# A change to a kernel

A Trainium2 kernel in Tile. Each change is traced through the code before it is run; then its result is given, and at the end why.

## The inputs

From the reference program:

~~~python
kernel_name = 'mk_adj_resnorm_d2_adj_512_8be6e3'
def setup_inputs(seed: int = 0):
    np.random.seed(seed)
    _w = jnp.asarray
    def _rec_inputs():
        import jax
        import jax.numpy as jnp
        _gk = jax.random.key(seed)
        x = -0.001547 + 1.001 * jax.random.normal(jax.random.fold_in(_gk, 1), (128, 128, 512), jnp.float32)
        _w = (1.0 + jnp.arange(128, dtype=jnp.float32)) ** -0.5
        _w = _w / _w.mean()
        _pij = jnp.clip(0.125 * _w[:, None] * _w[None, :], 0.0, 1.0)
        _a = jax.random.uniform(jax.random.fold_in(_gk, 2), (128, 128)) < _pij
        _a = jnp.logical_or(_a, jnp.swapaxes(_a, -1, -2))
        _a = jnp.logical_or(_a, jnp.eye(128, dtype=bool))
        _af = _a.astype(jnp.float32)
        _af = _af * jax.random.uniform(jax.random.fold_in(_gk, 3), (128, 128), jnp.float32, 0.05, 0.237401)
        adj = _af
        return x, adj
    x, adj = _rec_inputs()
    def _L0_gnn_setup():
        import jax, jax.numpy as jnp
        import numpy as np
        key = jax.random.key(seed)
        k1, k2, k3, k4 = jax.random.split(key, 4)
        B, D, N = (4, 128, 512)
        scale = 1.0 / np.sqrt(2 * D)
        x = jax.random.normal(k1, (B, D, N), dtype=jnp.float32)
        W1 = jax.random.normal(k2, (D, D), dtype=jnp.float32) * scale
        W2 = jax.random.normal(k3, (D, D), dtype=jnp.float32) * scale
        b = jax.random.normal(k4, (D,), dtype=jnp.float32) * scale
        return {'x': x, 'W1': W1, 'W2': W2, 'b': b}
    _L0_gnn_all = _L0_gnn_setup()
    _L0_gnn_in = {k: v for k, v in _L0_gnn_all.items() if k in ('b', )}
    del _L0_gnn_all
    def _L1_gnn_setup():
        import jax, jax.numpy as jnp
        import numpy as np
        B, N, D, H = (16, 1025, 512, 8)
        LN_EPS = 1e-05
        def _make_mask(key, n):
            n_proto = n - 1
            adj = jax.random.bernoulli(key, 0.03, (n_proto, n_proto)).astype(jnp.float32)
            adj = jnp.clip(adj + adj.T + jnp.eye(n_proto, dtype=jnp.float32), 0.0, 1.0)
            mask = jnp.zeros((n, n), dtype=jnp.float32)
            mask = mask.at[0, :].set(1.0).at[:, 0].set(1.0)
            mask = mask.at[1:, 1:].set(adj)
            return mask
        key = jax.random.key(seed)
        ks = jax.random.split(key, 7)
        s = 1.0 / np.sqrt(D)
        return {'x': jax.random.normal(ks[0], (B, N, D), dtype=jnp.float32), 'w_qkv': jax.random.uniform(ks[1], (D, 3 * D), dtype=jnp.float32, minval=-s, maxval=s), 'w_proj': jax.random.uniform(ks[2], (D, D), dtype=jnp.float32, minval=-s, maxval=s), 'b_proj': jnp.zeros((D,), dtype=jnp.float32), 'ln_gamma': jnp.ones((D,), dtype=jnp.float32), 'ln_beta': jnp.zeros((D,), dtype=jnp.float32), 'attn_mask': _make_mask(ks[3], N)}
    _L1_gnn_all = _L1_gnn_setup()
    _L1_gnn_in = {k: v for k, v in _L1_gnn_all.items() if k in ('w_qkv', 'w_proj', 'b_proj', 'ln_gamma', 'ln_beta', )}
    del _L1_gnn_all
    return {
        "x": x,
        "adj": adj,
        "L0_gnn_b": _L0_gnn_in["b"],
        "L1_gnn_w_qkv": _L1_gnn_in["w_qkv"],
        "L1_gnn_w_proj": _L1_gnn_in["w_proj"],
        "L1_gnn_b_proj": _L1_gnn_in["b_proj"],
        "L1_gnn_ln_gamma": _L1_gnn_in["ln_gamma"],
        "L1_gnn_ln_beta": _L1_gnn_in["ln_beta"],
    }
~~~

## The kernel

This version passes the check below.

~~~python
from contextlib import ExitStack
import concourse.bass as bass
import concourse.tile as tile
from concourse import mybir
from concourse.bass import ds, ts
from concourse.masks import make_identity
from concourse._compat import with_exitstack
F32 = mybir.dt.float32
AF = mybir.ActivationFunctionType
ALU = mybir.AluOpType
AX = mybir.AxisListType
@with_exitstack
def kernel_body(
    ctx: ExitStack,
    tc: tile.TileContext,
    x: bass.AP,
    adj: bass.AP,
    l0_b: bass.AP,
    w_qkv: bass.AP,
    w_proj: bass.AP,
    b_proj: bass.AP,
    ln_gamma: bass.AP,
    ln_beta: bass.AP,
    out: bass.AP,
):
    nc = tc.nc
    B, P, D = x.shape
    H = 8
    HD = D // H
    KC = D // P
    G = 4
    GT = G * P
    HT = GT // 2
    HE = D // 2
    NG = B // G
    NP = H // 2
    Q = 4
    QS = P // Q
    LA = 10
    EPS = 1e-5
    SCALE = HD ** -0.5
    const = ctx.enter_context(tc.tile_pool(name="const", bufs=1))
    sb = ctx.enter_context(tc.tile_pool(name="sb", bufs=1))
    small = ctx.enter_context(tc.tile_pool(name="small", bufs=4))
    dram = ctx.enter_context(tc.tile_pool(name="dram", bufs=3, space=bass.MemoryType.DRAM))
    psum = ctx.enter_context(tc.tile_pool(name="psum", bufs=1, space=bass.MemoryType.PSUM))
    pin = tc.keep_in_program_order
    def pe(*args, **kwargs):
        pin(nc.tensor.matmul(*args, **kwargs))
    def tt(eng, dst, a, b, op):
        pin(eng.tensor_tensor(dst, a, b, op))
    adj_sb = const.tile([P, P], F32, name="adj_sb")
    pin(nc.sync.dma_start(out=adj_sb, in_=adj))
    bias0 = const.tile([P, 1], F32, name="bias0")
    pin(nc.sync.dma_start(out=bias0, in_=l0_b.unsqueeze(1)))
    def broadcast(queue, name, src):
        t = const.tile([P, D], F32, name=name)
        pin(queue.dma_start(out=t, in_=src.partition_broadcast(P)))
        return t
    xs, pairs = {}, {}
    def load(q, *queues):
        tag, bufs = ("o", 3) if 2 <= q <= 4 else ("x", 2)
        pairs[q] = t = sb.tile([P, 2, D], F32, tag=tag, name=f"x_{q}", bufs=bufs)
        for j, queue in enumerate(queues):
            pin(queue.dma_start(out=t[:, j], in_=x[2 * q + j]))
        if not queues:
            pin(nc.sync.dma_start(out=t, in_=x[ds(2 * q, 2)].rearrange("j p d -> p j d")))
        for j in range(2):
            xs[2 * q + j] = t[:, j]
    def weight_load(w, src, col1, col2, cols, width):
        rows = src.rearrange("(d c p) e -> d p c e", d=2, p=P)
        for i, d, col in ((0, 0, col1), (3, 0, col2), (1, 1, col1), (2, 1, col2)):
            pin(
                nc.sync.dma_start(
                    out=w[:, i, :, ds(cols, width)], in_=rows[d, :, :, ds(col + cols, width)]
                )
            )
    def weight_sums(w, cols, width):
        t = w[:, :, :, ds(cols, width)]
        b11, b21, b22, b12 = (t[:, i] for i in range(4))
        tt(nc.gpsimd, t[:, 4], b12, b11, ALU.subtract)
        tt(nc.gpsimd, t[:, 6], b22, b12, ALU.subtract)
        tt(nc.gpsimd, t[:, 5], b22, t[:, 4], ALU.subtract)
        tt(nc.gpsimd, t[:, 3], b21, t[:, 5], ALU.subtract)
    WQK = [P, 7, 2, D]
    wqk = sb.tile(WQK, F32, tag="wqk", name="wqk")
    wv = const.tile([P, 7, 2, HE], F32, name="wv")
    wp = const.tile([P, 7, 2, HE], F32, name="wp")
    for q in range(2):
        load(q, nc.scalar, nc.sync)
    be_bc = broadcast(nc.scalar, "be_bc", ln_beta)
    weight_load(wqk, w_qkv, 0, D, 0, HE)
    load(2)
    weight_load(wqk, w_qkv, 0, D, HE, HE)
    load(3)
    ident = const.tile([P, P], F32, name="ident")
    make_identity(nc, ident)
    mhalf = const.tile([P, 1], F32, name="mhalf")
    pin(nc.gpsimd.memset(mhalf, -0.5))
    ones = const.tile([1, P], F32, name="ones")
    pin(nc.gpsimd.memset(ones, 1.0))
    adjT = const.tile([P, P], F32, name="adjT")
    pt0 = psum.tile([P, P], F32, tag="po", name="pt0")
    pin(nc.tensor.transpose(pt0, adj_sb, ident))
    pin(nc.vector.tensor_copy(adjT, pt0))
    mask = const.tile([P, P], F32, name="mask")
    pin(nc.vector.tensor_scalar(mask, adj_sb, 0.0, -3.0e38, ALU.is_equal, ALU.mult))
    class Unit:
        def __init__(self, name, lefts, mm, out):
            self.name, self.lefts, self.mm, self.out = name, lefts, mm, out
            self.banks, self.snaps = {}, {}
        def product(self, i):
            bank, first = {1: (1, True), 6: (1, False), 7: (1, False), 2: (2, True),
                           5: (3, True), 3: (3, False), 4: (4, True)}[i]
            if first:
                self.banks[bank] = psum.tile(
                    [P, 2, HT], F32, tag=f"b{bank}", name=f"b{bank}_{self.name}"
                )
            self.mm(self.banks[bank], i - 1, self.lefts[i], first)
        def snap(self, k):
            t = sb.tile([P, 2, HT], F32, tag=f"u{k}", name=f"u{k}_{self.name}")
            pin(nc.scalar.copy(t, self.banks[1]))
            self.snaps[k] = t
        def result(self, half, col):
            bank, k = {(0, 0): (2, 1), (0, 1): (3, 2), (1, 0): (4, 3), (1, 1): (3, 3)}[half, col]
            pin(
                nc.vector.tensor_tensor(
                    self.out[half, col], self.banks[bank], self.snaps[k], ALU.add
                )
            )
    def left_sums(name, a11, a12, a21, a22):
        s = [
            sb.tile([P, 2, HT], F32, tag=f"{name[0]}s{k}", name=f"s{k}_{name}") for k in range(1, 5)
        ]
        return dict(zip((1, 2, 3, 4, 5, 6, 7), (a11, a12, s[3], a22, s[0], s[1], s[2]))), (
            (s[0], a21, a22, ALU.add),
            (s[1], s[0], a11, ALU.subtract),
            (s[2], a11, a21, ALU.subtract),
            (s[3], a12, s[1], ALU.subtract),
        )
    def run_sums(sums, eng=None):
        for dst, a, b, op in sums:
            tt(eng or nc.gpsimd, dst, a, b, op)
    def weight_stationary(w, cols):
        def mm(bank, i, left, first):
            for k in range(2):
                for c in range(2):
                    pe(
                        bank[:, k],
                        lhsT=w[:, i, c, ds(cols + k * P, P)],
                        rhs=left[:, c],
                        start=first and k == 0 and c == 0,
                        stop=True,
                        skip_group_check=True,
                    )
        return mm
    def tokens_stationary(w):
        def mm(bank, i, left, first):
            for k in range(2):
                for c in range(2):
                    pe(
                        bank[:, k],
                        lhsT=left[:, c, ts(k, P)],
                        rhs=w[:, i, c],
                        start=first and k == 0 and c == 0,
                        stop=True,
                        skip_group_check=True,
                    )
        return mm
    NC = 6
    stat_of = {}
    def bn(src, mv, k):
        st = small.tile([P, 6], F32, tag="st", name=f"st_{k}_{mv.name}")
        pin(nc.vector.bn_stats(st, src))
        pin(nc.vector.bn_aggr(mv[:, k], st))
    def finish_stats(mv, keys):
        n = len(keys)
        if n == 0:
            return
        sh = small.tile([P, NC], F32, tag="sh", name=f"sh_{mv.name}")
        pin(nc.vector.tensor_scalar(sh[:, :n], mv[:, :n, 0], -1.0, None, ALU.mult))
        rs = small.tile([P, NC], F32, tag="rs", name=f"rs_{mv.name}")
        pin(nc.gpsimd.tensor_scalar(rs[:, :n], mv[:, :n, 1], EPS, None, ALU.add))
        tt(nc.gpsimd, rs[:, :n], rs[:, :n], mhalf.to_broadcast([P, n]), ALU.pow)
        tt(nc.gpsimd, sh[:, :n], sh[:, :n], rs[:, :n], ALU.mult)
        for k, key in enumerate(keys):
            stat_of[key] = rs[:, k : k + 1], sh[:, k : k + 1]
    def normalize(dst, src, key):
        rs, sh = stat_of.pop(key)
        pin(nc.scalar.activation(dst, src, AF.Identity, bias=sh, scale=rs))
    pas, rr, xts, x1T, spill = {}, {}, {}, {}, {}
    def l0_mm(f, tag="pa"):
        pas[f] = psum.tile([P, D], F32, tag=tag, name=f"pa_{f}")
        pe(pas[f], lhsT=adjT, rhs=xs[f], start=True, stop=True)
    def l0_max(f):
        amax = small.tile([P, 1], F32, tag="amax", name=f"amax_{f}")
        pin(nc.vector.tensor_reduce(amax, pas.pop(f), AX.X, ALU.max))
        rr[f] = small.tile([P, 1], F32, tag="r", name=f"r_{f}")
        pin(nc.vector.tensor_scalar(rr[f], amax, bias0, 0.0, ALU.add, ALU.max))
    def l0_add(f):
        pin(nc.scalar.activation(xs[f], xs[f], AF.Identity, bias=rr.pop(f)))
    def l0_norm(f):
        normalize(xs[f], xs[f], ("y", f))
    def x1T_tile(g):
        if g not in x1T:
            x1T[g] = sb.tile([P, 2, KC, 2, Q, QS], F32, tag="x1T", name=f"x1T_{g}", bufs=2)
        return x1T[g]
    def l0_transpose(q):
        xts[q] = sb.tile([P, Q, KC, 2, QS], F32, tag="xt", name=f"xt_{q}", bufs=2)
        for j in range(2):
            pin(
                nc.vector.transpose(
                    xts[q][:, :, :, j].rearrange("p q c b -> p c q b"),
                    xs[2 * q + j].rearrange("p (c q a) -> p c q a", c=KC, q=Q),
                )
            )
    def l0_transpose_pe(f):
        g, h, j = place(f)
        ps = psum.tile([P, KC, P], F32, tag=f"pss{j % 2}", name=f"pt_{f}")
        for c in range(KC):
            pin(nc.tensor.transpose(ps[:, c], xs[f][:, ts(c, P)], ident))
        pin(
            nc.vector.tensor_copy(x1T_tile(g)[:, h, :, j].rearrange("p c i b -> p c (i b)"), ps)
        )
    def l0_move(q, parts):
        g, h = divmod(q, 2)
        t = x1T_tile(g)[:, h].rearrange("p c j i b -> p (c j) i b")
        for k in parts:
            i, r = divmod(k, Q)
            pin(
                nc.sync.dma_start(
                    out=t[ds(r * QS, QS), :, i],
                    in_=xts[q][ds(i * QS, QS), r].rearrange("p c j b -> p (c j) b"),
                )
            )
    def l0_beta(q):
        t = pairs[q]
        tt(nc.gpsimd, t, t, be_bc.unsqueeze(1).to_broadcast([P, 2, D]), ALU.add)
    def l0_spill(q):
        spill[q] = dram.tile([P, 2, D], F32, tag="spill", name=f"spill_{q}", bufs=14)
        pin(nc.sync.dma_start(out=spill[q], in_=pairs.pop(q)))
    x_lefts, qk, vs = {}, {}, {}
    def x_sums(g):
        t = x1T[g].rearrange("p h c j i b -> p h c (j i b)")
        blocks = [t[:, h, ds(2 * d, 2)] for h in range(2) for d in range(2)]
        x_lefts[g], sums = left_sums(f"x_{g}", *blocks)
        return sums
    def qk_unit(g, q):
        for h in range(2):
            qk[g, q, h] = sb.tile(
                [P, 2, 2, HT], F32, tag=f"qk{h}", name=f"qk_{g}_{q}_{h}", bufs=2 + h
            )
        out = {(h, c): qk[g, q, h][:, c] for h in range(2) for c in range(2)}
        return Unit(f"qk_{g}_{q}", x_lefts[g], weight_stationary(wqk, 2 * q * P), out)
    def v_unit(g):
        for h in range(2):
            vs[g, h] = sb.tile([P, 2, D], F32, tag="v", name=f"v_{g}_{h}", bufs=2)
        out = {(h, c): vs[g, h][:, :, ds(c * HE, HE)] for h in range(2) for c in range(2)}
        return Unit(f"v_{g}", x_lefts.pop(g), tokens_stationary(wv), out)
    pss, prob, psums, pT, pos, oT = {}, {}, {}, {}, {}, {}
    nmax = {}
    def place(b):
        g, j = divmod(b, G)
        return g, j // 2, j % 2
    def scores(b, banks=("pss0", "pss1")):
        g, h, jj = place(b)
        pss[b] = [
            psum.tile([P, NP, P], F32, tag=tag, name=f"pss{par}_{b}")
            for par, tag in enumerate(banks)
        ]
        for pr in range(NP):
            for par in range(2):
                t = qk[g, pr // 2, h][ds(par * HD, HD), :, pr % 2, ts(jj, P)]
                pe(pss[b][par][:, pr], lhsT=t[:, 0], rhs=t[:, 1], start=True, stop=True)
    def softmax_max(b):
        s = sb.tile([P, 2, NP, P], F32, tag="s", name=f"s_{b}", bufs=2)
        for par in range(2):
            pin(
                nc.vector.scalar_tensor_tensor(
                    s[:, par],
                    pss[b][par],
                    SCALE,
                    mask.unsqueeze(1).to_broadcast([P, NP, P]),
                    ALU.mult,
                    ALU.add,
                )
            )
        del pss[b]
        prob[b] = s.rearrange("p a h m -> p (a h) m")
        nmax[b] = small.tile([P, H], F32, tag="nmax", name=f"nmax_{b}")
        pin(nc.vector.tensor_reduce(nmax[b], prob[b], AX.X, ALU.max, negate=True))
    def softmax_exp(b, heads=range(H)):
        if 0 in heads:
            psums[b] = small.tile([P, H], F32, tag="sums", name=f"sums_{b}")
        for i in heads:
            pin(
                nc.scalar.activation(
                    prob[b][:, i],
                    prob[b][:, i],
                    AF.Exp,
                    bias=nmax[b][:, i : i + 1],
                    accum_out=psums[b][:, i : i + 1],
                )
            )
    def softmax_div(b):
        rec = small.tile([P, H], F32, tag="rec", name=f"rec_{b}")
        pin(nc.vector.reciprocal(rec, psums.pop(b)))
        p = prob[b]
        tt(nc.vector, p, p, rec.unsqueeze(2).to_broadcast([P, H, P]), ALU.mult)
    us, hops = {}, {}
    def prob_transpose(b):
        us[b] = u = sb.tile([P, Q, H, QS], F32, tag="pu", name=f"pu_{b}", bufs=2)
        pin(
            nc.vector.transpose(
                u.rearrange("p q h b -> p h q b"),
                prob.pop(b).rearrange("p h (q a) -> p h q a", q=Q),
            )
        )
    def prob_write(b):
        hops[b] = dram.tile([Q, QS, Q, H * QS], F32, tag="hop", name=f"hop_{b}")
        pin(
            nc.sync.dma_start(
                out=hops[b].rearrange("i a q f -> (i a) (q f)"),
                in_=us.pop(b).rearrange("p q h b -> p (q h b)"),
            )
        )
    def prob_read(b):
        hop = hops.pop(b)
        pT[b] = sb.tile([P, Q, H, QS], F32, tag="pT", name=f"pT_{b}", bufs=2)
        for q in range(Q):
            pin(
                nc.sync.dma_start(
                    out=pT[b][ds(q * QS, QS)].rearrange("a i h b -> a i (h b)"),
                    in_=hop[:, :, q].rearrange("i a f -> a i f"),
                )
            )
    def prob_move(b):
        prob_transpose(b)
        prob_write(b)
        prob_read(b)
    def attend(b, tag="po"):
        g, h, jj = place(b)
        v, t = vs[g, h], pT.pop(b)
        pos[b] = psum.tile([P, NP, P], F32, tag=tag, name=f"po_{b}")
        for pr in range(NP):
            for par in range(2):
                pe(
                    pos[b][ds(par * HD, HD), pr],
                    lhsT=v[:, jj, ds((2 * pr + par) * HD, HD)],
                    rhs=t[:, :, par * NP + pr],
                    start=True,
                    stop=True,
                )
    def attend_copy(b):
        g, h, jj = place(b)
        if jj == 0:
            oT[g, h] = sb.tile([P, KC, HT], F32, tag="oT", name=f"oT_{g}_{h}", bufs=2)
        pin(nc.scalar.copy(oT[g, h][:, :, ts(jj, P)], pos.pop(b)))
    o_lefts, os_ = {}, {}
    def o_sums(g):
        blocks = [oT[g, h][:, ds(2 * d, 2)] for h in range(2) for d in range(2)]
        o_lefts[g], sums = left_sums(f"o_{g}", *blocks)
        return sums
    def o_unit(g):
        for h in range(2):
            os_[g, h] = sb.tile([P, 2, D], F32, tag="o", name=f"o_{g}_{h}", bufs=3)
        out = {(h, c): os_[g, h][:, :, ds(c * HE, HE)] for h in range(2) for c in range(2)}
        return Unit(f"o_{g}", o_lefts[g], tokens_stationary(wp), out)
    def last_load():
        t = sb.tile(WQK, F32, tag="wqk", name="wlast")
        w = t[:, :2].rearrange("p a b e -> p (a b) e")
        pin(nc.sync.dma_start(out=w, in_=w_proj.rearrange("(c p) e -> p c e", p=P)))
        return w, t[:, 2:].rearrange("p a b e -> p (a b) e")
    def add_bias(dst, cols):
        pe(dst, lhsT=ones, rhs=bp_bc[0:1, cols], start=False, stop=True, skip_group_check=True)
    def last_project(b, w, tag):
        g, h, jj = place(b)
        ps = psum.tile([P, D], F32, tag=tag, name=f"pp_{b}")
        for c in range(KC):
            pe(
                ps,
                lhsT=oT[g, h][:, c, ts(jj, P)],
                rhs=w[:, c],
                start=c == 0,
                stop=True,
                skip_group_check=True,
            )
        add_bias(ps, slice(0, D))
        os_[b] = ps
    zs, xr = {}, {}
    def o_of(b):
        g, h, jj = place(b)
        return os_[b] if b in os_ else os_[g, h][:, jj]
    def tail_bias(q):
        g, h = divmod(q, 2)
        t = os_[g, h]
        tt(nc.gpsimd, t, t, bp_bc.unsqueeze(1).to_broadcast([P, 2, D]), ALU.add)
    def tail_reload(q):
        xr[q] = sb.tile([P, 2, D], F32, tag="xr", name=f"xr_{q}", bufs=2)
        pin(nc.sync.dma_start(out=xr[q], in_=spill.pop(q)))
        for j in range(2):
            rs_[2 * q + j] = xr[q][:, j]
    def tail_reload_one(b, place):
        rs_[b] = place
        pin(nc.sync.dma_start(out=place, in_=spill[b // 2][:, b % 2]))
    rs_, zp = {}, {}
    def tail_inner(q):
        zp[q] = sb.tile([P, 2, D], F32, tag="z", name=f"z_{q}")
        for j in range(2):
            b = 2 * q + j
            normalize(zp[q][:, j], o_of(b), ("o", b))
            zs[b] = rs_[b]
    def tail_residual(q):
        z, r, (g, h) = zp.pop(q), xr.pop(q), divmod(q, 2)
        rs_pair[q] = r
        tt(nc.gpsimd, z, z, ga_bc.unsqueeze(1).to_broadcast([P, 2, D]), ALU.mult)
        tt(nc.gpsimd, z, z, os_[g, h], ALU.add)
        tt(nc.gpsimd, r, r, z, ALU.add)
    def tail_outer(q):
        for b in (2 * q, 2 * q + 1):
            normalize(zs[b], zs[b], ("z", b))
    def tail_store(q):
        pair = rs_pair.pop(q)
        pin(nc.sync.dma_start(out=out[ds(2 * q, 2)].rearrange("j p d -> p j d"), in_=pair))
    rs_pair, ends = {}, {}
    class Rows:
        def __getitem__(self, b):
            return o_of(b)
    o_rows = Rows()
    def z_tile(b):
        q, j = divmod(b, 2)
        tag, bufs = {58: ("x", 2), 59: ("x", 2), 60: ("z", 1), 61: ("xt", 2)}.get(q, ("xs", 1))
        if tag == "xs":
            zs[b] = sb.tile([P, D], F32, tag=f"xs{b - B + G + 1}", name=f"z_{b}")
            return
        if q not in ends:
            ends[q] = sb.tile([P, 2, D], F32, tag=tag, name=f"zl_{q}", bufs=bufs)
        zs[b] = ends[q][:, j]
    def tail_inner_one(b):
        z_tile(b)
        normalize(zs[b], o_of(b), ("o", b))
    def tail_residual_one(b):
        tt(nc.gpsimd, zs[b], zs[b], ga_bc, ALU.mult)
        tt(nc.gpsimd, zs[b], zs[b], o_of(b), ALU.add)
        tt(nc.gpsimd, zs[b], zs[b], rs_.pop(b), ALU.add)
    def tail_fused(b, mean):
        z_tile(b)
        z, o, (rs, _) = zs[b], o_of(b), stat_of.pop(("o", b))
        stt = nc.vector.scalar_tensor_tensor
        pin(stt(z, o, mean, ga_bc, ALU.subtract, ALU.mult))
        pin(stt(z, z, rs, o, ALU.mult, ALU.add))
        tt(nc.vector, z, z, rs_.pop(b), ALU.add)
    def tail_outer_one(b):
        z = zs.pop(b)
        normalize(z, z, ("z", b))
        pin(nc.sync.dma_start(out=out[b], in_=z))
    def stats(name, *items):
        mv = small.tile([P, NC, 2], F32, tag="mv", name=f"mv_{name}")
        for k, (kind, b) in enumerate(items):
            bn({"o": o_of, "z": zs.get, "y": xs.get}[kind](b), mv, k)
        finish_stats(mv, items)
        return mv
    for f, tag in enumerate(("pa", "po", "b3", "b4")):
        l0_mm(f, tag)
    mv = [small.tile([P, NC, 2], F32, tag="mv", name=f"mv_first_{k}") for k in range(2)]
    for f in range(G):
        l0_max(f)
        l0_add(f)
        if f > 0:
            bn(xs[f - 1], mv[(f - 1) // 2], (f - 1) % 2)
        if f == 2:
            finish_stats(mv[0], [("y", 0), ("y", 1)])
    bn(xs[3], mv[1], 1)
    finish_stats(mv[1], [("y", 2), ("y", 3)])
    weight_sums(wqk, 0, HE)
    weight_sums(wqk, HE, HE)
    for f in range(G):
        l0_norm(f)
    for f in range(G):
        l0_transpose_pe(f)
    sums = x_sums(0)
    cur = qk_unit(0, 0)
    load(4)
    weight_load(wv, w_qkv, 2 * D, 2 * D + HE, 0, HE)
    cur.product(1)
    cur.snap(1)
    cur.product(2)
    run_sums(sums, nc.vector)
    for q in range(2):
        l0_beta(q)
        l0_spill(q)
    cur.result(0, 0)
    cur.product(6)
    cur.snap(2)
    cur.product(5)
    for f, tag in zip(range(G, 2 * G), ("pa", "po", "pss0", "pss1")):
        l0_mm(f, tag)
    for f in range(G, 2 * G):
        l0_max(f)
        l0_add(f)
    cur.product(4)
    cur.product(7)
    stats("second", *(("y", f) for f in range(G, 2 * G)))
    before = cur
    cur = qk_unit(0, 1)
    load(5)
    weight_load(wp, w_proj, 0, HE, 0, HE)
    ga_bc = broadcast(nc.sync, "ga_bc", ln_gamma)
    bp_bc = broadcast(nc.sync, "bp_bc", b_proj)
    weight_sums(wv, 0, HE)
    before.snap(3)
    before.result(1, 1)
    before.result(1, 0)
    for f in range(G, G + 2):
        l0_norm(f)
    cur.product(1)
    cur.snap(1)
    cur.product(2)
    cur.result(0, 0)
    before.product(3)
    before.result(0, 1)
    for f in range(G + 2, 2 * G):
        l0_norm(f)
    cur.product(6)
    cur.snap(2)
    cur.product(5)
    for q in range(2, 4):
        l0_transpose(q)
    for q in range(2, 4):
        l0_beta(q)
        l0_move(q, range(Q * Q))
    for f, tag in ((8, "pa"), (9, "po")):
        l0_mm(f, tag)
        l0_max(f)
        l0_add(f)
    for q in range(2, 4):
        l0_spill(q)
    cur.product(4)
    cur.product(7)
    stats("third", ("y", 8), ("y", 9))
    before = cur
    def tails(p):
        return [q if q >= 0 else None for q in (p - 3, p - 4, p - 5)]
    for p in range(B // 2 - 3):
        g, ph = divmod(p, 2)
        a, b = 2 * p, 2 * p + 1
        first = v_unit(0) if p == 0 else qk_unit(g + 1, ph)
        n = p + 4 if p + 4 < B // 2 else None
        f = p + 5 if p + 5 < B // 2 else None
        ta, tb, to = tails(p)
        mv = small.tile([P, NC, 2], F32, tag="mv", name=f"mv_{p}")
        keys = []
        def one(kind, src, q):
            for t in (2 * q, 2 * q + 1):
                bn(src[t], mv, len(keys))
                keys.append((kind, t))
        if p > 0:
            attend(a - 2)
            before.snap(3)
            attend_copy(a - 2)
            attend(b - 2, "pa")
            attend_copy(b - 2)
            scores(a)
            scores(b, ("po", "pa"))
        else:
            before.snap(3)
        before.result(1, 1)
        if ph == 0 and p > 0:
            run_sums(xsums[2:3])
        if ph == 0 and ta is not None:
            tail_bias(ta)
        if ph == 0 and g > 0:
            run_sums(o_sums(g - 1))
        if n is not None:
            for j in range(2):
                l0_norm(2 * n + j)
        if tb is not None:
            tail_inner(tb)
            tail_residual(tb)
        if p > 0:
            softmax_max(a)
        before.result(1, 0)
        if p > 0:
            softmax_max(b)
        first.product(1)
        first.snap(1)
        first.product(2)
        if p > 0:
            softmax_exp(a)
        first.result(0, 0)
        before.product(3)
        before.result(0, 1)
        if p == 0:
            scores(a)
            scores(b, ("po", "pa"))
            softmax_max(a)
            softmax_max(b)
            softmax_exp(a)
        if ph == 0 and p > 0:
            run_sums(xsums[3:])
        if n is not None:
            l0_transpose(n)
            l0_move(n, range(8))
            l0_beta(n)
        if ph == 1 and ta is not None:
            tail_bias(ta)
        first.product(6)
        softmax_exp(b, range(4))
        first.snap(2)
        softmax_exp(b, range(4, H))
        first.product(5)
        first.product(4)
        first.product(7)
        softmax_div(a)
        prob_transpose(a)
        prob_write(a)
        if n is not None:
            l0_move(n, range(8, 11))
        prob_read(a)
        if ph == 1 and tb is not None:
            one("z", zs, tb)
        if ph == 0 and ta is not None:
            one("o", o_rows, ta)
        first.snap(3)
        softmax_div(b)
        prob_transpose(b)
        prob_write(b)
        if n is not None:
            l0_move(n, range(11, 14))
        prob_read(b)
        first.result(1, 1)
        first.result(1, 0)
        if f is not None:
            for j in range(2):
                l0_mm(2 * f + j, f"pss{j}")
        if to is not None:
            tail_outer(to)
            tail_store(to)
        if n is not None:
            l0_move(n, range(14, 16))
            l0_spill(n)
        if ta is not None:
            tail_reload(ta)
        if p + 6 < B // 2:
            load(p + 6)
        if p == 0:
            weight_sums(wp, 0, HE)
            xsums = x_sums(1)
            run_sums(xsums[:3])
            second = qk_unit(1, 0)
        else:
            second = v_unit(g + 1) if ph else o_unit(g - 1)
        second.product(1)
        second.snap(1)
        second.product(2)
        if f is not None:
            for j in range(2):
                l0_max(2 * f + j)
                l0_add(2 * f + j)
        if ph == 0 and tb is not None:
            one("z", zs, tb)
        if ph == 1 and ta is not None:
            one("o", o_rows, ta)
        first.product(3)
        first.result(0, 1)
        second.product(6)
        second.snap(2)
        second.product(5)
        second.result(0, 0)
        second.product(4)
        second.product(7)
        if p == 0:
            run_sums(xsums[3:])
        if f is not None:
            one("y", xs, f)
        finish_stats(mv, keys)
        if ph == 1 and g + 2 < NG:
            xsums = x_sums(g + 2)
            run_sums(xsums[:2])
        before = second
    L = B - 1
    p = B // 2 - 3
    a, b = 2 * p, 2 * p + 1
    first = qk_unit(NG - 1, 1)
    attend(a - 2)
    before.snap(3)
    attend_copy(a - 2)
    attend(b - 2, "pa")
    attend_copy(b - 2)
    scores(a)
    scores(b, ("po", "pa"))
    before.result(1, 1)
    tail_inner(p - 4)
    tail_residual(p - 4)
    softmax_max(a)
    before.result(1, 0)
    softmax_max(b)
    first.product(1)
    first.snap(1)
    first.product(2)
    softmax_exp(a)
    first.result(0, 0)
    before.product(3)
    before.result(0, 1)
    first.product(6)
    softmax_exp(b, range(4))
    first.snap(2)
    softmax_exp(b, range(4, H))
    first.product(5)
    first.product(4)
    first.product(7)
    for q in (p - 3, p - 2):
        tail_bias(q)
    softmax_div(a)
    prob_move(a)
    mv = small.tile([P, NC, 2], F32, tag="mv", name="mv_last")
    bn(zs[2 * p - 8], mv, 0)
    bn(zs[2 * p - 7], mv, 1)
    first.snap(3)
    softmax_div(b)
    prob_move(b)
    first.result(1, 1)
    first.result(1, 0)
    tail_outer(p - 5)
    tail_store(p - 5)
    tail_reload(p - 3)
    second = v_unit(NG - 1)
    second.product(1)
    second.snap(1)
    second.product(2)
    for k in range(4):
        bn(o_of(2 * p - 6 + k), mv, 2 + k)
    finish_stats(mv, [("z", 2 * p - 8), ("z", 2 * p - 7)] + [("o", 2 * p - 6 + k) for k in range(4)])
    first.product(3)
    first.result(0, 1)
    scores(L - 3)
    softmax_max(L - 3)
    second.product(6)
    second.snap(2)
    second.product(5)
    softmax_exp(L - 3)
    second.result(0, 0)
    second.product(4)
    second.product(7)
    wlast, room = last_load()
    for t in (L - 9, L - 8):
        tail_reload_one(t, room[:, t - L + 9])
    before = second
    attend(L - 5)
    before.snap(3)
    attend_copy(L - 5)
    attend(L - 4, "pa")
    attend_copy(L - 4)
    sums = o_sums(NG - 2)
    cur = o_unit(NG - 2)
    scores(L - 2)
    before.result(1, 1)
    run_sums(sums)
    tail_outer(p - 4)
    for t in (L - 11, L - 10):
        tail_inner_one(t)
        tail_residual_one(t)
    softmax_max(L - 2)
    before.result(1, 0)
    cur.product(1)
    cur.snap(1)
    cur.product(2)
    for k in range(2):
        add_bias(cur.banks[2][:, k], slice(0, HE))
    before.product(3)
    for t in (L - 9, L - 8):
        tail_inner_one(t)
    softmax_div(L - 3)
    prob_move(L - 3)
    softmax_exp(L - 2)
    tail_store(p - 4)
    for t in range(L - 7, L + 1):
        tail_reload_one(t, room[:, t - L + 9])
    cur.result(0, 0)
    before.result(0, 1)
    scores(L - 1)
    cur.product(4)
    for k in range(2):
        add_bias(cur.banks[4][:, k], slice(0, HE))
    cur.product(6)
    cur.snap(2)
    cur.product(5)
    for k in range(2):
        add_bias(cur.banks[3][:, k], slice(HE, D))
    cur.product(7)
    for t in (L - 9, L - 8):
        tail_residual_one(t)
    softmax_div(L - 2)
    prob_move(L - 2)
    softmax_max(L - 1)
    attend(L - 3)
    attend_copy(L - 3)
    last_project(L - 3, wlast, "b2")
    scores(L)
    mv = small.tile([P, NC, 2], F32, tag="mv", name="mv_last_1")
    bn(zs[L - 11], mv, 0)
    softmax_max(L)
    softmax_exp(L - 1)
    bn(zs[L - 10], mv, 1)
    finish_stats(mv, [("z", L - 11), ("z", L - 10)])
    cur.snap(3)
    attend(L - 2, "pa")
    attend_copy(L - 2)
    last_project(L - 2, wlast, "b1")
    softmax_exp(L)
    softmax_div(L - 1)
    prob_move(L - 1)
    cur.result(1, 1)
    cur.result(1, 0)
    cur.product(3)
    stats("last_2", ("o", L - 5), ("o", L - 4))
    for t in (L - 11, L - 10):
        tail_outer_one(t)
    for t in (L - 5, L - 4):
        tail_inner_one(t)
        tail_residual_one(t)
    softmax_div(L)
    prob_move(L)
    cur.result(0, 1)
    attend(L - 1)
    attend_copy(L - 1)
    last_project(L - 1, wlast, "b4")
    mv3 = stats("last_3", ("o", L - 3), ("o", L - 2), ("o", L - 7), ("o", L - 6))
    stats("last_4", ("z", L - 9), ("z", L - 8))
    for t in (L - 7, L - 6):
        tail_inner_one(t)
        tail_residual_one(t)
    for t in (L - 9, L - 8):
        tail_outer_one(t)
    tail_fused(L - 3, mv3[:, 0, 0:1])
    tail_fused(L - 2, mv3[:, 1, 0:1])
    attend(L, "pa")
    attend_copy(L)
    last_project(L, wlast, "b3")
    mv5 = stats("last_5", ("o", L - 1), ("z", L - 3), ("z", L - 2))
    mv6 = stats("last_6", ("o", L), ("z", L - 5), ("z", L - 4))
    tail_fused(L - 1, mv5[:, 0, 0:1])
    for t in (L - 3, L - 2):
        tail_outer_one(t)
    tail_fused(L, mv6[:, 0, 0:1])
    for t in (L - 5, L - 4):
        tail_outer_one(t)
    stats("last_7", ("z", L - 1), ("z", L - 7), ("z", L - 6))
    stats("last_8", ("z", L))
    for t in (L - 1, L - 7, L - 6, L):
        tail_outer_one(t)
_INS = [
    "x",
    "adj",
    "L0_gnn_b",
    "L1_gnn_w_qkv",
    "L1_gnn_w_proj",
    "L1_gnn_b_proj",
    "L1_gnn_ln_gamma",
    "L1_gnn_ln_beta",
]
_OUTS = [((128, 128, 512), "float32")]
def kernel(**inputs):
    import numpy as _np
    import concourse.bacc as _bacc
    import concourse.tile as _tile
    from concourse import mybir as _mybir
    from concourse.bass_utils import run_bass_kernel_spmd as _run
    nc = _bacc.Bacc("TRN2", target_bir_lowering=False, num_devices=1)
    arrays, args = {}, []
    for name in _INS:
        a = _np.ascontiguousarray(inputs[name])
        arrays[f"in_{name}_dram"] = a
        args.append(
            nc.dram_tensor(
                f"in_{name}_dram", a.shape, _mybir.dt.from_np(a.dtype), kind="ExternalInput"
            ).ap()
        )
    for i, (shape, dtype) in enumerate(_OUTS):
        dt = _mybir.dt.from_np(_np.dtype(dtype))
        args.append(nc.dram_tensor(f"out_{i}_dram", shape, dt, kind="ExternalOutput").ap())
    with _tile.TileContext(nc) as tc:
        kernel_body(tc, *args)
    r = _run(nc, [arrays], core_ids=[0])
    got = tuple(r.results[0][f"out_{i}_dram"] for i in range(len(_OUTS)))
    return got[0]
~~~

## The check

Each version is built for the chip and then run in the instruction-level simulator with its race detector on. The run must end, and the outputs must be finite and agree with the reference within bounds. A version can fail by a data race, a semaphore race, a deadlock, NaN or inf, wrong values, a read of memory that it has not written, or a refusal by the build. The simulator fills memory that was never written with NaN and refuses most reads of bytes that still belong to an earlier tile. Tile gives a tile its slot at its first write; tiles of one tag take their slots in the order in which the code first writes them, while other ready work may be reordered; a deadlock over slots is found when the kernel is built. The race detector takes semaphore waits and drains, with what follows from them, as order. Queue order serves between TensorE's matmuls and transposes, except in the row-tile case below; on another engine it does not order a compute instruction's write after an earlier compute instruction's read, whatever the distance. It also counts as data races, when nothing orders them, two engines on one PSUM bank and 32-partition quadrant, reads included; two matmuls from different row tiles of one tiling mode into one bank and quadrant; and two Pool instructions in which different Q7 cores both read or both write the same 16 partitions, the cores being counted from each operand's start partition. A wait on an engine's compute instruction covers its earlier compute instructions. Most reads of SBUF or PSUM bytes last written under another tensor's name are refused, padding included.

## Change 1, to the kernel above

~~~diff
--- before.py
+++ after.py
@@ -188,7 +188,7 @@
     def normalize(dst, src, key):
         rs, sh = stat_of.pop(key)
         pin(nc.scalar.activation(dst, src, AF.Identity, bias=sh, scale=rs))
-    pas, rr, xts, x1T, spill = {}, {}, {}, {}, {}
+    pas, rr, xts, xhops, x1T, spill = {}, {}, {}, {}, {}, {}
     def l0_mm(f, tag="pa"):
         pas[f] = psum.tile([P, D], F32, tag=tag, name=f"pa_{f}")
         pe(pas[f], lhsT=adjT, rhs=xs[f], start=True, stop=True)
@@ -222,15 +222,22 @@
         pin(
             nc.vector.tensor_copy(x1T_tile(g)[:, h, :, j].rearrange("p c i b -> p c (i b)"), ps)
         )
-    def l0_move(q, parts):
+    def l0_write(q):
+        xhops[q] = dram.tile([Q, QS, Q, KC * 2 * QS], F32, tag="xhop", name=f"xhop_{q}")
+        pin(
+            nc.sync.dma_start(
+                out=xhops[q].rearrange("i a q f -> (i a) (q f)"),
+                in_=xts.pop(q).rearrange("p q c j b -> p (q c j b)"),
+            )
+        )
+    def l0_read(q):
         g, h = divmod(q, 2)
-        t = x1T_tile(g)[:, h].rearrange("p c j i b -> p (c j) i b")
-        for k in parts:
-            i, r = divmod(k, Q)
+        hop = xhops.pop(q)
+        for r in range(Q):
             pin(
                 nc.sync.dma_start(
-                    out=t[ds(r * QS, QS), :, i],
-                    in_=xts[q][ds(i * QS, QS), r].rearrange("p c j b -> p (c j) b"),
+                    out=x1T_tile(g)[ds(r * QS, QS), h].rearrange("a c j i b -> a i (c j) b"),
+                    in_=hop[:, :, r].rearrange("i a (c b) -> a i c b", b=QS),
                 )
             )
     def l0_beta(q):
@@ -363,7 +370,8 @@
         return sums
     def o_unit(g):
         for h in range(2):
-            os_[g, h] = sb.tile([P, 2, D], F32, tag="o", name=f"o_{g}_{h}", bufs=3)
+            tag, bufs = ("x", 2) if g == NG - 2 else ("o", 3)
+            os_[g, h] = sb.tile([P, 2, D], F32, tag=tag, name=f"o_{g}_{h}", bufs=bufs)
         out = {(h, c): os_[g, h][:, :, ds(c * HE, HE)] for h in range(2) for c in range(2)}
         return Unit(f"o_{g}", o_lefts[g], tokens_stationary(wp), out)
     def last_load():
@@ -429,7 +437,7 @@
     o_rows = Rows()
     def z_tile(b):
         q, j = divmod(b, 2)
-        tag, bufs = {58: ("x", 2), 59: ("x", 2), 60: ("z", 1), 61: ("xt", 2)}.get(q, ("xs", 1))
+        tag, bufs = {58: ("xt", 2), 59: ("xt", 2), 60: ("z", 1), 61: ("qk0", 2)}.get(q, ("xs", 1))
         if tag == "xs":
             zs[b] = sb.tile([P, D], F32, tag=f"xs{b - B + G + 1}", name=f"z_{b}")
             return
@@ -476,7 +484,7 @@
     weight_sums(wqk, HE, HE)
     for f in range(G):
         l0_norm(f)
-    for f in range(G):
+    for f in range(2):
         l0_transpose_pe(f)
     sums = x_sums(0)
     cur = qk_unit(0, 0)
@@ -484,6 +492,8 @@
     weight_load(wv, w_qkv, 2 * D, 2 * D + HE, 0, HE)
     cur.product(1)
     cur.snap(1)
+    for f in range(2, G):
+        l0_transpose_pe(f)
     cur.product(2)
     run_sums(sums, nc.vector)
     for q in range(2):
@@ -513,9 +523,9 @@
     before.result(1, 0)
     for f in range(G, G + 2):
         l0_norm(f)
+    cur.product(2)
     cur.product(1)
     cur.snap(1)
-    cur.product(2)
     cur.result(0, 0)
     before.product(3)
     before.result(0, 1)
@@ -526,9 +536,10 @@
     cur.product(5)
     for q in range(2, 4):
         l0_transpose(q)
+        l0_write(q)
+        l0_beta(q)
     for q in range(2, 4):
-        l0_beta(q)
-        l0_move(q, range(Q * Q))
+        l0_read(q)
     for f, tag in ((8, "pa"), (9, "po")):
         l0_mm(f, tag)
         l0_max(f)
@@ -541,7 +552,8 @@
     before = cur
     def tails(p):
         return [q if q >= 0 else None for q in (p - 3, p - 4, p - 5)]
-    for p in range(B // 2 - 3):
+    LAST = B // 2 - 4
+    for p in range(LAST + 1):
         g, ph = divmod(p, 2)
         a, b = 2 * p, 2 * p + 1
         first = v_unit(0) if p == 0 else qk_unit(g + 1, ph)
@@ -570,64 +582,68 @@
         if ph == 0 and ta is not None:
             tail_bias(ta)
         if ph == 0 and g > 0:
-            run_sums(o_sums(g - 1))
+            sums = o_sums(g - 1)
+            run_sums(sums[:3])
         if n is not None:
             for j in range(2):
                 l0_norm(2 * n + j)
         if tb is not None:
             tail_inner(tb)
-            tail_residual(tb)
         if p > 0:
             softmax_max(a)
         before.result(1, 0)
         if p > 0:
             softmax_max(b)
-        first.product(1)
-        first.snap(1)
-        first.product(2)
-        if p > 0:
+            first.product(1)
+            first.snap(1)
+            first.product(2)
             softmax_exp(a)
+        else:
+            first.product(2)
+            first.product(1)
+            first.snap(1)
         first.result(0, 0)
         before.product(3)
         before.result(0, 1)
+        if ph == 0 and p > 0:
+            run_sums(xsums[3:])
+        if ph == 0 and g > 0:
+            run_sums(sums[3:])
+        if tb is not None:
+            tail_residual(tb)
+        if n is not None:
+            l0_transpose(n)
+            l0_write(n)
+            l0_beta(n)
+        if ph == 1 and ta is not None:
+            tail_bias(ta)
+        first.product(6)
         if p == 0:
+            first.snap(2)
             scores(a)
             scores(b, ("po", "pa"))
             softmax_max(a)
             softmax_max(b)
             softmax_exp(a)
-        if ph == 0 and p > 0:
-            run_sums(xsums[3:])
-        if n is not None:
-            l0_transpose(n)
-            l0_move(n, range(8))
-            l0_beta(n)
-        if ph == 1 and ta is not None:
-            tail_bias(ta)
-        first.product(6)
-        softmax_exp(b, range(4))
-        first.snap(2)
-        softmax_exp(b, range(4, H))
+            softmax_exp(b)
+        else:
+            softmax_exp(b, range(4))
+            first.snap(2)
+            softmax_exp(b, range(4, H))
         first.product(5)
         first.product(4)
         first.product(7)
+        if n is not None:
+            l0_read(n)
         softmax_div(a)
-        prob_transpose(a)
-        prob_write(a)
-        if n is not None:
-            l0_move(n, range(8, 11))
-        prob_read(a)
+        prob_move(a)
         if ph == 1 and tb is not None:
             one("z", zs, tb)
         if ph == 0 and ta is not None:
             one("o", o_rows, ta)
         first.snap(3)
         softmax_div(b)
-        prob_transpose(b)
-        prob_write(b)
-        if n is not None:
-            l0_move(n, range(11, 14))
-        prob_read(b)
+        prob_move(b)
         first.result(1, 1)
         first.result(1, 0)
         if f is not None:
@@ -637,32 +653,32 @@
             tail_outer(to)
             tail_store(to)
         if n is not None:
-            l0_move(n, range(14, 16))
             l0_spill(n)
         if ta is not None:
             tail_reload(ta)
         if p + 6 < B // 2:
             load(p + 6)
         if p == 0:
-            weight_sums(wp, 0, HE)
             xsums = x_sums(1)
             run_sums(xsums[:3])
             second = qk_unit(1, 0)
+        elif p == LAST:
+            second = qk_unit(g + 1, 1)
         else:
             second = v_unit(g + 1) if ph else o_unit(g - 1)
-        second.product(1)
+        for i in (1, 2) if f is not None else (2, 1):
+            second.product(i)
         second.snap(1)
-        second.product(2)
         if f is not None:
             for j in range(2):
                 l0_max(2 * f + j)
                 l0_add(2 * f + j)
+        first.product(3)
+        first.result(0, 1)
         if ph == 0 and tb is not None:
             one("z", zs, tb)
         if ph == 1 and ta is not None:
             one("o", o_rows, ta)
-        first.product(3)
-        first.result(0, 1)
         second.product(6)
         second.snap(2)
         second.product(5)
@@ -671,6 +687,8 @@
         second.product(7)
         if p == 0:
             run_sums(xsums[3:])
+        if p == 1:
+            weight_sums(wp, 0, HE)
         if f is not None:
             one("y", xs, f)
         finish_stats(mv, keys)
@@ -679,171 +697,159 @@
             run_sums(xsums[:2])
         before = second
     L = B - 1
-    p = B // 2 - 3
-    a, b = 2 * p, 2 * p + 1
-    first = qk_unit(NG - 1, 1)
-    attend(a - 2)
+    po_pa = ("po", "pa")
+    def biased(unit, i):
+        unit.product(i)
+        bank, cols = {2: (2, slice(0, HE)), 5: (3, slice(HE, D)), 4: (4, slice(0, HE))}[i]
+        for k in range(2):
+            add_bias(unit.banks[bank][:, k], cols)
+    before, o_u, v_u = second, o_unit(NG - 3), v_unit(NG - 1)
+    attend(L - 7)
     before.snap(3)
-    attend_copy(a - 2)
-    attend(b - 2, "pa")
-    attend_copy(b - 2)
-    scores(a)
-    scores(b, ("po", "pa"))
+    attend_copy(L - 7)
+    attend(L - 6, "pa")
+    attend_copy(L - 6)
+    scores(L - 5)
+    scores(L - 4, po_pa)
     before.result(1, 1)
-    tail_inner(p - 4)
-    tail_residual(p - 4)
-    softmax_max(a)
+    tail_inner(B // 2 - 7)
+    softmax_max(L - 5)
     before.result(1, 0)
-    softmax_max(b)
-    first.product(1)
-    first.snap(1)
-    first.product(2)
-    softmax_exp(a)
-    first.result(0, 0)
+    softmax_max(L - 4)
+    o_u.product(1)
+    o_u.snap(1)
+    biased(o_u, 2)
+    softmax_exp(L - 5)
+    o_u.result(0, 0)
     before.product(3)
     before.result(0, 1)
-    first.product(6)
-    softmax_exp(b, range(4))
-    first.snap(2)
-    softmax_exp(b, range(4, H))
-    first.product(5)
-    first.product(4)
-    first.product(7)
-    for q in (p - 3, p - 2):
-        tail_bias(q)
-    softmax_div(a)
-    prob_move(a)
-    mv = small.tile([P, NC, 2], F32, tag="mv", name="mv_last")
-    bn(zs[2 * p - 8], mv, 0)
-    bn(zs[2 * p - 7], mv, 1)
-    first.snap(3)
-    softmax_div(b)
-    prob_move(b)
-    first.result(1, 1)
-    first.result(1, 0)
-    tail_outer(p - 5)
-    tail_store(p - 5)
-    tail_reload(p - 3)
-    second = v_unit(NG - 1)
-    second.product(1)
-    second.snap(1)
-    second.product(2)
-    for k in range(4):
-        bn(o_of(2 * p - 6 + k), mv, 2 + k)
-    finish_stats(mv, [("z", 2 * p - 8), ("z", 2 * p - 7)] + [("o", 2 * p - 6 + k) for k in range(4)])
-    first.product(3)
-    first.result(0, 1)
+    tail_residual(B // 2 - 7)
+    o_u.product(6)
     scores(L - 3)
+    softmax_exp(L - 4, range(4))
+    o_u.snap(2)
+    softmax_exp(L - 4, range(4, H))
+    softmax_div(L - 5)
+    prob_move(L - 5)
+    biased(o_u, 5)
     softmax_max(L - 3)
-    second.product(6)
-    second.snap(2)
-    second.product(5)
-    softmax_exp(L - 3)
-    second.result(0, 0)
-    second.product(4)
-    second.product(7)
+    scores(L - 2, po_pa)
+    biased(o_u, 4)
+    o_u.product(7)
+    softmax_exp(L - 3, range(4))
+    o_u.snap(3)
+    softmax_exp(L - 3, range(4, H))
+    softmax_div(L - 4)
+    prob_move(L - 4)
+    softmax_max(L - 2)
+    o_u.result(1, 1)
+    o_u.result(1, 0)
+    tail_outer(B // 2 - 8)
+    tail_store(B // 2 - 8)
+    tail_reload(B // 2 - 6)
     wlast, room = last_load()
-    for t in (L - 9, L - 8):
+    for t in range(L - 9, L + 1):
         tail_reload_one(t, room[:, t - L + 9])
-    before = second
+    v_u.product(2)
+    v_u.product(1)
+    v_u.snap(1)
+    o_u.product(3)
+    softmax_exp(L - 2, range(4))
+    o_u.result(0, 1)
+    v_u.result(0, 0)
+    v_u.product(6)
+    v_u.snap(2)
+    softmax_exp(L - 2, range(4, H))
+    v_u.product(5)
+    v_u.product(4)
+    v_u.product(7)
+    softmax_div(L - 3)
+    prob_transpose(L - 3)
+    prob_write(L - 3)
+    stats(
+        "last_1",
+        ("z", L - 13), ("z", L - 12), ("o", L - 11), ("o", L - 10), ("o", L - 9), ("o", L - 8),
+    )
     attend(L - 5)
-    before.snap(3)
+    v_u.snap(3)
     attend_copy(L - 5)
     attend(L - 4, "pa")
     attend_copy(L - 4)
-    sums = o_sums(NG - 2)
-    cur = o_unit(NG - 2)
-    scores(L - 2)
-    before.result(1, 1)
-    run_sums(sums)
-    tail_outer(p - 4)
-    for t in (L - 11, L - 10):
+    prob_read(L - 3)
+    scores(L - 1)
+    v_u.result(1, 1)
+    for t in range(L - 11, L - 7):
         tail_inner_one(t)
-        tail_residual_one(t)
-    softmax_max(L - 2)
-    before.result(1, 0)
-    cur.product(1)
-    cur.snap(1)
-    cur.product(2)
-    for k in range(2):
-        add_bias(cur.banks[2][:, k], slice(0, HE))
-    before.product(3)
-    for t in (L - 9, L - 8):
-        tail_inner_one(t)
-    softmax_div(L - 3)
-    prob_move(L - 3)
-    softmax_exp(L - 2)
-    tail_store(p - 4)
-    for t in range(L - 7, L + 1):
-        tail_reload_one(t, room[:, t - L + 9])
-    cur.result(0, 0)
-    before.result(0, 1)
-    scores(L - 1)
-    cur.product(4)
-    for k in range(2):
-        add_bias(cur.banks[4][:, k], slice(0, HE))
-    cur.product(6)
-    cur.snap(2)
-    cur.product(5)
-    for k in range(2):
-        add_bias(cur.banks[3][:, k], slice(HE, D))
-    cur.product(7)
-    for t in (L - 9, L - 8):
-        tail_residual_one(t)
+    tail_residual_one(L - 11)
+    softmax_max(L - 1)
+    scores(L, po_pa)
+    v_u.result(1, 0)
+    run_sums(o_sums(NG - 2))
+    o_u = o_unit(NG - 2)
+    o_u.product(1)
+    o_u.snap(1)
+    biased(o_u, 2)
     softmax_div(L - 2)
     prob_move(L - 2)
-    softmax_max(L - 1)
+    softmax_exp(L - 1)
+    softmax_max(L)
+    o_u.result(0, 0)
+    v_u.product(3)
+    v_u.result(0, 1)
+    for t in range(L - 10, L - 7):
+        tail_residual_one(t)
+    o_u.product(6)
+    softmax_exp(L, range(4))
+    o_u.snap(2)
+    softmax_exp(L, range(4, H))
+    biased(o_u, 5)
+    biased(o_u, 4)
+    o_u.product(7)
+    softmax_div(L - 1)
+    prob_move(L - 1)
     attend(L - 3)
+    o_u.snap(3)
     attend_copy(L - 3)
-    last_project(L - 3, wlast, "b2")
-    scores(L)
-    mv = small.tile([P, NC, 2], F32, tag="mv", name="mv_last_1")
-    bn(zs[L - 11], mv, 0)
-    softmax_max(L)
-    softmax_exp(L - 1)
-    bn(zs[L - 10], mv, 1)
-    finish_stats(mv, [("z", L - 11), ("z", L - 10)])
-    cur.snap(3)
     attend(L - 2, "pa")
     attend_copy(L - 2)
-    last_project(L - 2, wlast, "b1")
-    softmax_exp(L)
-    softmax_div(L - 1)
-    prob_move(L - 1)
-    cur.result(1, 1)
-    cur.result(1, 0)
-    cur.product(3)
-    stats("last_2", ("o", L - 5), ("o", L - 4))
-    for t in (L - 11, L - 10):
-        tail_outer_one(t)
+    tail_outer(B // 2 - 7)
+    tail_store(B // 2 - 7)
+    o_u.result(1, 1)
+    softmax_div(L)
+    prob_move(L)
+    o_u.result(1, 0)
+    o_u.product(3)
+    o_u.result(0, 1)
+    stats("last_2", ("o", L - 5), ("o", L - 4), ("z", L - 11), ("z", L - 10))
+    last_project(L - 3, wlast, "b2")
+    last_project(L - 2, wlast, "pss0")
     for t in (L - 5, L - 4):
         tail_inner_one(t)
         tail_residual_one(t)
-    softmax_div(L)
-    prob_move(L)
-    cur.result(0, 1)
     attend(L - 1)
     attend_copy(L - 1)
-    last_project(L - 1, wlast, "b4")
-    mv3 = stats("last_3", ("o", L - 3), ("o", L - 2), ("o", L - 7), ("o", L - 6))
-    stats("last_4", ("z", L - 9), ("z", L - 8))
+    for t in (L - 11, L - 10):
+        tail_outer_one(t)
+    last_project(L - 1, wlast, "pss1")
+    stats("last_3", ("z", L - 9), ("z", L - 8), ("o", L - 7), ("o", L - 6))
+    mv = stats("last_4", ("o", L - 3), ("o", L - 2))
     for t in (L - 7, L - 6):
         tail_inner_one(t)
         tail_residual_one(t)
+    attend(L, "pa")
+    attend_copy(L)
+    last_project(L, wlast, "b1")
     for t in (L - 9, L - 8):
         tail_outer_one(t)
-    tail_fused(L - 3, mv3[:, 0, 0:1])
-    tail_fused(L - 2, mv3[:, 1, 0:1])
-    attend(L, "pa")
-    attend_copy(L)
-    last_project(L, wlast, "b3")
-    mv5 = stats("last_5", ("o", L - 1), ("z", L - 3), ("z", L - 2))
-    mv6 = stats("last_6", ("o", L), ("z", L - 5), ("z", L - 4))
-    tail_fused(L - 1, mv5[:, 0, 0:1])
+    tail_fused(L - 3, mv[:, 0, 0:1])
+    tail_fused(L - 2, mv[:, 1, 0:1])
+    mv = stats("last_5", ("o", L - 1), ("z", L - 5), ("z", L - 4))
+    mv2 = stats("last_6", ("o", L), ("z", L - 3), ("z", L - 2))
+    tail_fused(L - 1, mv[:, 0, 0:1])
+    for t in (L - 5, L - 4):
+        tail_outer_one(t)
+    tail_fused(L, mv2[:, 0, 0:1])
     for t in (L - 3, L - 2):
-        tail_outer_one(t)
-    tail_fused(L, mv6[:, 0, 0:1])
-    for t in (L - 5, L - 4):
         tail_outer_one(t)
     stats("last_7", ("z", L - 1), ("z", L - 7), ("z", L - 6))
     stats("last_8", ("z", L))
~~~

### Trace

1. The hunks in order.
 - `xhops` is a new dict. `l0_move` becomes `l0_write`/`l0_read` through DRAM tag `xhop` (bufs 3).
 - `o_unit`: group NG-2=30 takes tag `x` (bufs 2).
 - `z_tile`: q 58 and 59 go to `xt`, q 61 to `qk0`.
 - Prelude: the transposes of frames 2 and 3 come after `snap(1)`; product 2 comes before product 1 in qk_0_1; the moves become write, beta, read.
 - Loop: `LAST`=60; o sums are split 3+1; `tail_residual` comes later; p=0 is reordered; `weight_sums(wp)` moves to p=1; p=60 takes `qk_unit(31, 1)` as second; the `one` calls come later.
 - Tail: rewritten. `o_unit(29)` now runs after the loop, as `v_unit(31)` already did, with new orders for scores, attends, projections and stats.

2. `l0_write`/`l0_read` layout. The xts tile is [128, 4, 4, 2, 32]. Flattened, each partition holds q (4) × 256 values, and the hop is [4, 32, 4, 256], with 128×1024 values on both sides. Does read r match the old move? Old: partitions r*32.., index i, from xts partitions i*32.., index r. New: `hop[:, :, r]` permuted to a i c b, with destination `a i (c j) b`; c steps 256 and j steps 128, so (c j) merges to 8 steps of 128. Both shapes are [32, 4, 8, 32], and the partition is dim 0 alone. The values agree. The SBUF side is a four-dimensional DMA pattern; the Trainium skill does not say that four dimensions are refused. This stays a small risk.

3. x1T slots (bufs 2). At p=0, `l0_read(4)` first-writes x1T[2], which needs x1T[0]. Its last direct read is v_0's product 4, and `l0_read(n)` is now written after `first.product(7)`. At p=2g the reader of x1T[g] was the v unit of p-1. Clear.

4. Prelude: product 1 of qk_0_0 reads a11, which is x1T[0] h=0, frames 0 and 1, and these are transposed before it. Frames 2 and 3 (h=1) are copied on VectorE before `run_sums(sums, nc.vector)` reads a21 and a22. Product 2 reads a12, h=0. For qk_0_1, bank b2 was freed by `cur.result(0, 0)` of the prior unit and b1 by `before.snap(3)`, so either order of products 1 and 2 works.

5. Loop, p=0. `scores(0)` and `scores(1)` now follow `first.snap(2)`. qk h=0 is complete after `before.result(0, 1)`; po and pa were released by `l0_max` of frames 8 and 9. Bank b3 for `first.product(5)` was freed by the same `result(0, 1)`. At p=1, `weight_sums(wp, 0, HE)` comes before the first wp use at p=2 (`o_unit(0)`).

6. Loop, middle trip p=20 (g=10). `o_sums(9)`: s1 to s3 run early. s4 = a12 - s2 runs after `before.product(3)` and before the o_9 unit's product 3, which is at p=21. Tags os1 to os4 were last read by o_8, finished at p=19. `tail_residual(16)` comes after `tail_inner(16)` and before `one("z", zs, tb)`. The o slots: os[8,0] is released at p=20 and os[9,1] is first written at p=21. That order holds.

7. Last trip p=60 (g=30, ph=0). It attends 118 and 119, scores 120 and 121, and runs `o_sums(29)` in full. `first` is qk_31_0 and `second` is qk_31_1. qk_31_1_0 takes the slot of qk_30_1_0, read last by `scores(121)` earlier. The important displacement: in the kernel before, trip p=60 ran `o_unit(29)` as second, with products 1, 2 and 4. Now those products are left for the tail, and `o_lefts[29]` still points into oT[29,0] and oT[29,1].

8. Tail, first lines, with L=127:
 `attend(L - 7)` (120, bank po); `before.snap(3)`; `attend_copy(L - 7)`; `attend(L - 6, "pa")`; `attend_copy(L - 6)`; `scores(L - 5)` (pss0, pss1); `scores(L - 4, po_pa)`; later `o_u.product(1)`, `biased(o_u, 2)`.
 Which slot does `attend_copy(120)` write? 120 has g=30, h=0, jj=0, so `oT[g, h] = sb.tile([P, KC, HT], F32, tag="oT", ..., bufs=2)` makes a new tile, first written there. First writes under this tag run: oT[29,0] at frame 116 (p=59), oT[29,1] at frame 118 (p=60), oT[30,0] at frame 120. With two slots the third must wait for one of the two to be released.

9. Are oT[29,0] and oT[29,1] still live? `blocks = [oT[g, h][:, ds(2 * d, 2)] ...]` and `left_sums` gives lefts 1: a11, 2: a12, 4: a22, the tiles themselves and not copies. So products 1 and 2 of o_29 read oT[29,0], and product 4 reads oT[29,1]. All three are written after `attend_copy(L - 7)`. Hence `attend_copy(120)` on ScalarE cannot start until at least TensorE's product 2 of o_29 is done.

10. Can TensorE get there first? `pe` pins every matmul in program order. Before o_29's product 1 stand attend 120 (po), attend 121 (pa), scores 122 and scores 123. Attend 121 has its bank: pa was freed by `softmax_max(121)`. Scores 123 uses `po_pa`, and po has one slot, held by pos[120] until `pin(nc.scalar.copy(oT[g, h]..., pos.pop(b)))`, which is `attend_copy(120)` itself. So: the copy waits for oT[29,0]; oT[29,0] waits for o_29 products 1 and 2; those stand behind scores 123; scores 123 waits for po; po waits for the copy. A closed cycle.

11. Could another path open it? Reordering other work does not help, since both the TensorE matmuls and the ScalarE copies pass through `pin`. No second po or third oT slot appears: the diff leaves `attend_copy` and `psum` bufs=1 alone. In normal trips oT[g,0] is first written at p=2g+1, one trip after o_{g-1}'s products at p=2g, so the cycle is confined to the displaced unit.

12. The remaining places, briefly. v_31_0 is first written after attends 120 and 121, v_31_1 after 122 and 123. qk0 for z 61 comes after scores 125. x slots for o_30 come after the spill of pair 63. `xt` tiles are freed by the last `l0_write`. The later `o_sums(NG - 2)` comes after its copies. None of these precedes the cycle.

13. Weighing: the step 10 cycle is certain on any schedule that respects `pin`, and it is met when slots are assigned at build. The only earlier competitor is a refusal of the four-dimensional DMA in `l0_read`, which no printed line supports. The forecast is a deadlock over the oT and po slots at the start of the tail.

Verdict before the run: it deadlocks (chance of passing: 3 in 100).

### Result

The version deadlocked.

~~~text
DeadlockException: Deadlock detected!
Tile qk_31_1_1_15846 (needed by I-15944, InstTensorTensor from kernel.py::127) is waiting for a slot of tag 'qk1' of pool 'sb' (bufs=3); all of that tag's slots are held by qk_30_0_1_15187, qk_30_1_1_15444, qk_31_0_1_15676.
Tile oT_30_0_15912 (needed by I-15913, InstTensorCopy from kernel.py::365) is waiting for a slot of tag 'oT' of pool 'sb' (bufs=2); all of that tag's slots are held by oT_29_0_15457, oT_29_1_15689.
Tile pss0_123_15934 (needed by I-15936, InstMatmult from kernel.py::49) is waiting for a slot of tag 'po' of pool 'psum' (bufs=1); all of that tag's slots are held by po_120_15901.
If the tiles on a line above must be live at the same time, raise bufs= for their tag or give some of them another tag.
  line 888, in kernel: with _tile.TileContext(nc) as tc:
~~~

## Trying a fix

Step 10 found this cycle: oT_30_0 waits on oT_29_0 and oT_29_1, pss0_123 waits on po_120. The qk1 line follows, because qk_30_0_1 and qk_30_1_1 are read by scores(123). One extra place for oT_30_0 opens it; tag "x" is idle then.

~~~diff
--- before.py
+++ after.py
@@ -362,5 +362,6 @@
         g, h, jj = place(b)
         if jj == 0:
-            oT[g, h] = sb.tile([P, KC, HT], F32, tag="oT", name=f"oT_{g}_{h}", bufs=2)
+            tag = "x" if (g, h) == (NG - 2, 0) else "oT"
+            oT[g, h] = sb.tile([P, KC, HT], F32, tag=tag, name=f"oT_{g}_{h}", bufs=2)
         pin(nc.scalar.copy(oT[g, h][:, :, ts(jj, P)], pos.pop(b)))
     o_lefts, os_ = {}, {}
~~~

Pairs 62 and 63 leave tag "x" by their spills at p=58 and p=59, so attend_copy(120) finds a slot of the same 4 KiB and frees po. os_[30, 0] takes the second slot; os_[30, 1] follows o_30's products 1 and 2, the last readers of oT_30_0. No space is added. The remaining risk is a race or layout fault elsewhere in the rewritten tail or in l0_read, which the build deadlock hid. Chance of passing: 86 in 100.

The patched version was refused by the build.

~~~text
ValueError: Unable to balance aps with more than 3 dims for APs x1T_1_369 and xhop_2_360 with shapes [32, 4, 8, 32] and [32, 4, 8, 32]; aps [[2048, 32], [32, 4], [128, 8], [1, 32]] and [[1024, 32], [32768, 4], [32, 8], [1, 32]]
  Generated at kernel.py:238
  line 889, in kernel: with _tile.TileContext(nc) as tc:
~~~

### A second try, on top of the first

No deadlock is reported now; the first try's cycle is gone, and lowering shows a fault it hid. The message gives x1T_1 strides 2048, 32, 128, 1 and xhop_2 strides 1024, 32768, 32, 1, over shape [32, 4, 8, 32]. That is l0_read: in x1T the index i lies inside (c j), while in the hop it is outermost, so neither side's order lets both merge, and four dims exceed three. Step 2 weighed this risk and took the four dims as legal. The hop itself can be laid out a, r, (c j), i, b. Each read is then 1024 contiguous values per partition on both sides, and each write of one i is [32, 32, 32], with (r c j) merged at stride 128 in the hop. Eight DMAs per pair keep the hop and replace sixteen moves; splitting the reads by i would need seventeen.

~~~diff
--- before.py
+++ after.py
@@ -224,11 +224,13 @@
         )
     def l0_write(q):
-        xhops[q] = dram.tile([Q, QS, Q, KC * 2 * QS], F32, tag="xhop", name=f"xhop_{q}")
-        pin(
-            nc.sync.dma_start(
-                out=xhops[q].rearrange("i a q f -> (i a) (q f)"),
-                in_=xts.pop(q).rearrange("p q c j b -> p (q c j b)"),
-            )
-        )
+        xhops[q] = dram.tile([QS, Q, KC * 2, Q, QS], F32, tag="xhop", name=f"xhop_{q}")
+        xt = xts.pop(q)
+        for i in range(Q):
+            pin(
+                nc.sync.dma_start(
+                    out=xhops[q][:, :, :, i].rearrange("a r m b -> a (r m) b"),
+                    in_=xt[ds(i * QS, QS)].rearrange("a r c j b -> a (r c j) b"),
+                )
+            )
     def l0_read(q):
         g, h = divmod(q, 2)
@@ -237,6 +239,6 @@
             pin(
                 nc.sync.dma_start(
-                    out=x1T_tile(g)[ds(r * QS, QS), h].rearrange("a c j i b -> a i (c j) b"),
-                    in_=hop[:, :, r].rearrange("i a (c b) -> a i c b", b=QS),
+                    out=x1T_tile(g)[ds(r * QS, QS), h].rearrange("a c j i b -> a (c j i b)"),
+                    in_=hop[:, r].rearrange("a m i b -> a (m i b)"),
                 )
             )
~~~

The write puts xts[i * 32 + a, r, c, j, b] at hop a, r, (c j), i, b, and the read puts it on partition r * 32 + a at c, j, i, b, the place l0_move gave it. No pattern passes three dims, and the hop keeps its size. New are four interleaved writes per hop, which the reads must all await. The simulator has not yet run the rewritten tail, so a race there is the larger risk. Chance of passing: 85 in 100.

The patched version passed the check.

The pass confirms that the two patches together suffice; nothing ran on a chip. Both cure their faults: group 30's first `oT` tile gets idle storage, and the hop's layout gives copies the build can lower. Given up are the single write per pair and the four reads' old form: eight DMAs, not five. A third `oT` slot, untested, is another place. Step 2 did not take "the four dims as legal"; it kept "a small risk".

## Why change 1 failed

A tile takes its slot at its first write, as the check's statement says, and `pin` keeps the matmuls in the code's order, so a reader moved behind the write that needs its slot can close a cycle. In the passing kernel `o_unit(29)` ran as second at p=60, ahead of copy 120. Change 1 puts its products behind `scores(L - 4, po_pa)`, which waits for the `po` bank that copy 120 frees.

The second fault has its own rule, shown by the build's message: a DMA is refused when its two sides cannot be balanced within three dims. `l0_move` named one i and one r per DMA and so stayed within them.

On a chip. The build stops while the instructions are being ordered, so no program exists and nothing reaches a chip.

The trace in hindsight. Steps 7 to 10 decided the case and hold: step 7 located the displaced unit, and steps 8 to 10 counted the slots and closed the cycle. The qk1 wait was not predicted and is a consequence. Step 2's check of values and its doubt about the four-dimensional DMA were both to the point, but the risk was weighed too low: the doubt became the second fault once the cycle was gone. Step 13 called that refusal an earlier competitor, but the build reported the deadlock first and the refusal only after the cycle was removed. The patched version rewrites `l0_write` and `l0_read`, and its pass speaks for the new form alone. No step rested on left-out lines.

To carry over. When a unit's matmuls are moved later past the copies that start the next group, list the tiles it still reads directly, count them with the new tile against `bufs`, and follow the pinned matmul order to see whether the reader stands behind a bank that the blocked copy must release. For a new DMA, count the dims left after merging on both sides together; a doubt there can be a fault that an earlier build error hides.
